# A change to a kernel

A Trainium2 kernel in Tile for eight cores. Each change is traced through the code before it is run; then its result is given, and at the end why.

## The inputs

From the reference program:

~~~python
kernel_name = 'mk_prb_d2_jaxref_r4_605626'
~~~

The reference program's inputs, by name, type and shape, before any split over the cores:

~~~text
L0_attn_x: bfloat16 [2, 2048, 256]
L0_attn_Wq: bfloat16 [256, 256]
L0_attn_bq: bfloat16 [256]
L0_attn_Wk: bfloat16 [256, 256]
L0_attn_bk: bfloat16 [256]
L0_attn_Wv: bfloat16 [256, 256]
L0_attn_bv: bfloat16 [256]
L0_attn_Wo: bfloat16 [256, 256]
L0_attn_bo: bfloat16 [256]
L0_ffn_router_w: bfloat16 [8, 256]
L0_ffn_w1: bfloat16 [8, 256, 512]
L0_ffn_w2: bfloat16 [8, 512, 256]
L1_attn_Wq: bfloat16 [256, 256]
L1_attn_bq: bfloat16 [256]
L1_attn_Wk: bfloat16 [256, 256]
L1_attn_bk: bfloat16 [256]
L1_attn_Wv: bfloat16 [256, 256]
L1_attn_bv: bfloat16 [256]
L1_attn_Wo: bfloat16 [256, 256]
L1_attn_bo: bfloat16 [256]
L1_ffn_Wg: bfloat16 [8, 256]
L1_ffn_W1: bfloat16 [8, 512, 256]
L1_ffn_W2: bfloat16 [8, 256, 512]
L1_ffn_W3: bfloat16 [8, 512, 256]
~~~

## The kernel

This version passes the check below. Parts that the changes do not touch are left out, as marked.

~~~python
import numpy as np
import concourse.bass as bass
import concourse.tile as tile
from concourse import mybir
from concourse.libnrt import PhysicalAddress, get_dma_mask_from_physical, logical_to_physical_core_id
from concourse.kernels.custom_comms.mesh import (
    tile_mesh_allgather_device,
    tile_mesh_alltoall_device,
)
F32, F16, BF16 = mybir.dt.float32, mybir.dt.float16, mybir.dt.bfloat16
ALU, ACT, AX = mybir.AluOpType, mybir.ActivationFunctionType, mybir.AxisListType
ALL8 = ("core_a", "core_b", "hbm")
GROUPS = [list(range(8))]
NE, NT, CAP, KSEL = 8, 4, 64, 512
ROUNDS = 7
EPS = 1e-5
def input_shard_spec():
    return {
        "L0_attn_x": ("core_a", ("core_b", "hbm"), None),
        "L1_ffn_W1": (ALL8, None, None),
        "L1_ffn_W2": (ALL8, None, None),
        "L1_ffn_W3": (ALL8, None, None),
    }
def _consts():
# ... lines 25 to 32 left out
    step = np.tile(np.repeat(r, 9), (128, 1))
    c32 = np.concatenate([blk, hot, offs, doff, step], 1).astype(np.float32)
    freq = 1.0 / 10000.0 ** np.array([0.0, 2.0])
    pos = (np.arange(8)[:, None, None] % 4) * 512 + np.arange(4)[None, None, :] * 128 + p[None, :, None]
# ... lines 37 to 44 left out
def kernel(tc, ins, outs):
# ... lines 46 to 52 left out
    with ExitStack() as st:
        pool = lambda name, bufs, **k: st.enter_context(tc.tile_pool(name=name, bufs=bufs, **k))
# ... lines 55 to 59 left out
        psA = pool("psA", 2, space=bass.MemoryType.PSUM)
        psR = pool("psR", 2, space=bass.MemoryType.PSUM)
        psB = pool("psB", 2, space=bass.MemoryType.PSUM)
        psC = pool("psC", 2, space=bass.MemoryType.PSUM)
        def T(p, shape, dt, name, **k):
            return p.tile(shape, dt, name=name, **k)
        def after(inst, prev):
            tc.add_manual_dep(inst.ins, prev.ins.name, mybir.DependencyInfo(mybir.DependencyClass.NoSync, mybir.DependencyReason.DATA))
            return inst
        def preload(func, prev=None):
            inst = s.preload_act_table(func)
            if prev is not None:
                after(inst, prev)
            return inst
# ... lines 74 to 97 left out
        def load_expert(e):
            sy.dma_start(out=w1s[:, e], in_=rsh(ins["L0_ffn_w1"][e]))
            sy.dma_start(out=w2s[:, e], in_=rsh(ins["L0_ffn_w2"][e]))
# ... lines 101 to 130 left out
        iott = T(cst, [128, CAP], F16, "iott")
        def diag(o, i, op=ALU.is_equal):
            g.affine_select(out=o[:], in_=i[:], pattern=[[1, 128]], compare_op=op, fill=0.0, base=0, channel_multiplier=-1)
        g.memset(onesb[:], 1.0)
# ... lines 135 to 142 left out
        def late_constants():
            g.memset(onesft[:], 1.0)
            diag(identft, onesft)
            g.memset(z512[:], 1.0 / 512)
            g.memset(phalf[:], 0.5)
            g.tensor_copy(out=hotc[:], in_=hot9)
        hotc = T(cst, [128, 9], F16, "hotc")
        ident, tri, ones, iota, identf, onesf = identt[:], trit[:], onest[:], iott[:], identft[:], onesft[:]
        def ln_stats(src):
            stats = T(sm, [128, 6], F32, "stats", bufs=4)
            v.bn_stats(out=stats[:], in_=src)
            return stats
        def ln_aggr(mv, i, stats):
            v.bn_aggr(out=mv[:, i, :], in_=stats[:])
        def ln_root(mv, rstd, i0, n):
            rs = rstd[:, i0 : i0 + n]
            v.tensor_scalar(out=rs, in0=mv[:, i0 : i0 + n, 1], scalar1=EPS, scalar2=None, op0=ALU.add)
            g.tensor_tensor(out=rs, in0=rs, in1=nhalf[:, 0:n], op=ALU.pow)
        def ln_bias(mv, rstd, i, n=1):
            nb = T(sm, [128, n], F32, "nb")
            v.scalar_tensor_tensor(out=nb[:], in0=mv[:, i : i + n, 0], scalar=-1.0, in1=rstd[:, i : i + n], op0=ALU.mult, op1=ALU.mult)
            return nb
        def ln_act(src, dst, nb, rstd, i, j=0):
            s.activation(out=dst[:, i, :], in_=src, func=ACT.Identity, scale=rstd[:, i : i + 1], bias=nb[:, j : j + 1])
        def ln_apply(src, dst, mv, rstd, i, eng):
            eng.tensor_scalar(out=dst[:, i, :], in0=src, scalar1=mv[:, i, 0:1], scalar2=rstd[:, i : i + 1], op0=ALU.subtract, op1=ALU.mult)
        def warm(n):
            pw = T(psC, [128, 4, 128], F32, "pw", tag="c")
            for _ in range(n):
                t.matmul(pw[:], lhsT=onesb[:], rhs=onesb[:].unsqueeze(1).to_broadcast([128, 4, 128]), start=True, stop=True)
        def transpose_pair(dst, src, i0, idn, dt, eng):
            pp = T(psC, [128, 2, 256], dt, "pp", tag="c")
            for ii in range(2):
                for k in range(2):
                    t.transpose(pp[:, k, ii * 128 : ii * 128 + 128], src[:, i0 + ii, k * 128 : k * 128 + 128], idn)
            return eng(dst[:, :, i0 * 128 : i0 * 128 + 256], pp[:])
        vcopy = lambda o, i: v.tensor_copy(out=o, in_=i)
        scopy = lambda o, i: s.copy(out=o, in_=i)
# ... lines 181 to 205 left out
        def new_slots():
            P = T(act, [128, NT, 8, CAP], F16, "P")
            Pw = T(act, [128, NT, 8, CAP], F16, "Pw")
            PT = T(act, [128, NT, 4, 128], F16, "PT")
            return P, Pw, PT
        def positions(mk, windowed, meanwhile=lambda: None):
            pp = T(psC, [128, NT, 8], F32, "ppos", tag="c")
            t.matmul(f2(pp[:]), lhsT=tri, rhs=f2(mk[:]), start=True, stop=not windowed)
            if windowed:
                t.matmul(pp[:, 1::2, :], lhsT=ones, rhs=mk[:, 0::2, :], start=False, stop=True)
            pos = T(act, [128, NT, 8], F16, "pos")
            pos0 = T(sm, [128, NT, 8], F32, "pos0")
            v.tensor_scalar(out=pos0[:], in0=mk[:], scalar1=-1.0, scalar2=1024.0, op0=ALU.add, op1=ALU.mult)
            meanwhile()
            v.tensor_tensor(out=pos[:], in0=pp[:], in1=pos0[:], op=ALU.add)
            return pos
        def onehot(P, pos, i0, n, eng):
            eng.tensor_tensor(out=P[:, i0 : i0 + n], in0=iota.unsqueeze(1).unsqueeze(1).to_broadcast([128, n, 8, CAP]), in1=pos[:, i0 : i0 + n].unsqueeze(3).to_broadcast([128, n, 8, CAP]), op=ALU.is_equal)
        def weighted(Pw, P, w, i0, n, eng):
            eng.tensor_tensor(out=Pw[:, i0 : i0 + n], in0=P[:, i0 : i0 + n], in1=w[:, i0 : i0 + n].unsqueeze(3).to_broadcast([128, n, 8, CAP]), op=ALU.mult)
        def slots_t(PT, Pw, i0):
            pt_ = T(psC, [128, 2, 4, 128], F16, "ppt1", tag="c")
            for ii in range(2):
                for q in range(4):
                    t.transpose(pt_[:, ii, q, :], Pw[:, i0 + ii, 2 * q : 2 * q + 2, :].rearrange("p e c -> p (e c)"), ident)
            scopy(PT[:, i0 : i0 + 2], pt_[:])
        ov = T(act, [128, 2, NT, 8], F32, "ov")
        ovi = T(cst, [1, 2], mybir.dt.int32, "ovi")
        def overflow(layer, pos):
            cnt = T(sm, [128, 1], F16, "cnt")
            v.tensor_scalar(out=ov[:, layer], in0=pos[:], scalar1=float(CAP), scalar2=0.0, op0=ALU.is_ge, op1=ALU.add, accum_out=cnt[:])
            def total():
                pn = T(psC, [1, 1], F32, "pn", tag="c")
                t.matmul(pn[:], lhsT=cnt[:], rhs=onest[:, 0:1], start=True, stop=True)
                return lambda: v.tensor_copy(out=ovi[:, layer : layer + 1], in_=pn[:])
            return total
        def overflowed(layer):
            return nc.values_load(ovi[:, layer : layer + 1], min_val=0, max_val=128 * NT * 8)
        def dense(layer, up, down):
            with tc.For_i(0, NE, 1) as e:
                hd = T(act, [128, 4, 512], F16, "hd", tag="ssb")
                for m in range(4):
                    up(bass.ds(e, 1), m, hd[:, m, :])
                for i in range(NT):
                    pd = T(psC, [128, 256], F32, "pd", tag="c")
                    for m in range(4):
                        t.matmul(pd[:], lhsT=hd[:, m, i * 128 : i * 128 + 128], rhs=down(bass.ds(e, 1), m), start=(m == 0), stop=(m == 3))
                    yd = T(rot, [128, 256], F32, "yd", tag="r")
                    v.tensor_scalar(out=yd[:], in0=pd[:], scalar1=ov[:, layer, i, bass.ds(e, 1)], scalar2=None, op0=ALU.mult)
                    t.matmul(res(i), lhsT=identf, rhs=yd[:], start=False, stop=True, skip_group_check=True)
# ... lines 256 to 268 left out
        def project0(i, on_act=False):
# ... lines 270 to 276 left out
            def finish():
                for po_, c0, c1 in ((pq, 0, 512), (pv, 512, 768)):
                    if on_act:
                        scopy(qkv[:, i, c0:c1], po_[:])
                    else:
                        v.tensor_tensor(out=qkv[:, i, c0:c1], in0=po_[:], in1=bqkv[:, c0:c1], op=ALU.add)
                rope(i)
            return finish
        def router_logits():
# ... lines 286 to 295 left out
            v.tensor_copy(out=wsums[:], in_=lgp[:, NT, :])
            v.tensor_tensor(out=mws[:], in0=wsums[:].unsqueeze(1).to_broadcast([128, NT, 8]), in1=mv0[:, :, 0:1].to_broadcast([128, NT, 8]), op=ALU.mult)
            v.tensor_tensor(out=lg[:], in0=lgp[:, 0:NT, :], in1=mws[:], op=ALU.subtract)
            for i in range(NT):
                v.max(out=top[:, i, :], in_=lg[:, i, :])
            v.tensor_tensor(out=mk0[:], in0=lg[:], in1=top[:, :, 1:2].to_broadcast([128, NT, 8]), op=ALU.is_ge)
            return lg, top
        def router_exp(lg, top):
            g.tensor_tensor(out=lg[:], in0=lg[:], in1=top[:, :, 0:1].to_broadcast([128, NT, 8]), op=ALU.subtract)
            g.tensor_tensor(out=lg[:], in0=lg[:], in1=rstd0[:].unsqueeze(2).to_broadcast([128, NT, 8]), op=ALU.mult)
            s.activation(out=lg[:], in_=lg[:], func=ACT.Exp)
        def router_weights(lg):
            v.tensor_tensor(out=lg[:], in0=lg[:], in1=mk0[:], op=ALU.mult)
            den = T(sm, [128, NT], F32, "den")
            v.reduce_sum(out=den[:], in_=lg[:], axis=AX.X)
            v.reciprocal(out=den[:], in_=den[:])
            v.tensor_scalar(out=den[:], in0=den[:], scalar1=64.0, scalar2=None, op0=ALU.mult)
            v.tensor_tensor(out=wr[:], in0=lg[:], in1=den[:].unsqueeze(2).to_broadcast([128, NT, 8]), op=ALU.mult)
        def kv_product():
            kvp = T(psC, [128, 2, 128], F32, "kvp", tag="c")
            for h in range(2):
                for i in range(NT):
                    t.matmul(kvp[:, h, :], lhsT=qkv[:, i, 512 + h * 128 : 640 + h * 128], rhs=qkv[:, i, 256 + h * 128 : 384 + h * 128], start=(i == 0), stop=(i == NT - 1))
            kvm = T(sm, [128, 2, 8, 16], F32, "kvm")
            for h in range(2):
                v.tensor_tensor(out=kvm[:, h], in0=kvp[:, h, :].rearrange("p (b j) -> p b j", j=16), in1=blk.unsqueeze(2).to_broadcast([128, 8, 16]), op=ALU.mult)
            kvc = T(act, [128, 2, 16], F32, "kvc")
            v.reduce_sum(out=kvc[:], in_=kvm[:].rearrange("p h b j -> p h j b"), axis=AX.X)
            tile_mesh_allgather_device(tc, kva[:], kvc[:].rearrange("p h j -> p (h j)"), "R p f -> S p R f", replica_groups=GROUPS)
        def own_expert(j):
            pp = T(psB, [128, 1024], BF16, "ppw", tag="b")
            if j < 2:
                for k in range(2):
                    for a in range(4):
                        t.transpose(pp[:, k * 512 + a * 128 : k * 512 + a * 128 + 128], n13[:, j, a, k * 128 : k * 128 + 128], identb[:])
            else:
                for k in range(4):
                    for a in range(2):
                        t.transpose(pp[:, k * 256 + a * 128 : k * 256 + a * 128 + 128], n2[:, a, k * 128 : k * 128 + 128], identb[:])
            s.copy(out=mine[:, j, :], in_=pp[:])
        def share_up():
            tile_mesh_allgather_device(tc, share13[:].rearrange("p r j f -> p r (j f)"), mine[:, 0:2].rearrange("p j f -> p (j f)"), "R p f -> S p R f", replica_groups=GROUPS, stream="w")
        def share_down():
            tile_mesh_allgather_device(tc, share2[:], mine[:, 2], "R p f -> S p R f", replica_groups=GROUPS, stream="v")
        bvt = T(cst, [128, 2], BF16, "bvt")
        sq = T(sm, [128, 2, 8], F32, "sq")
        nw = T(sm, [128, 1], F32, "nw")
        def layer1_biases():
            ptb = T(psC, [128, 6], BF16, "ptb", tag="c")
            t.transpose(ptb[:], b1r[:], identb[:6, :6])
            v.tensor_copy(out=bqk1[:], in_=ptb[:, 0:4])
            v.tensor_copy(out=bvt[:], in_=ptb[:, 4:6])
        def gate_weights():
            g.tensor_tensor(out=sq[:], in0=wrg[:, :, 8:16], in1=wrg[:, :, 8:16], op=ALU.mult)
            g.memset(wgrep[:], 0.0)
            for k in range(2):
                for hv in range(2):
                    g.tensor_copy(out=wgrep[:, k, hv, :, :, hv], in_=wrg[:, k, 8:16].unsqueeze(2).to_broadcast([128, 8, 8]))
        def layer1_prep():
            pbo = T(psC, [128, 256], F32, "pbo", tag="c")
            for h in range(2):
                t.matmul(pbo[:], lhsT=bvt[:, h : h + 1].to_broadcast([128, 128]), rhs=wo[:, 1, h, :], start=(h == 0), stop=(h == 1))
            v.tensor_tensor(out=bo1[:], in0=pbo[:], in1=bo2[:, 1, :], op=ALU.add)
            pnw = T(psC, [128, 8], F32, "pnw", tag="c")
            for k in range(2):
                t.matmul(pnw[:], lhsT=onesf, rhs=sq[:, k, :], start=(k == 0), stop=(k == 1))
            nw8 = T(sm, [128, 8], F32, "nw8")
            v.scalar_tensor_tensor(out=nw8[:], in0=pnw[:], scalar=16.2 * 16.2, in1=pc[:, 24:32], op0=ALU.mult, op1=ALU.mult, accum_out=nw[:])
            g.tensor_tensor(out=nw[:], in0=nw[:], in1=phalf[:], op=ALU.pow)
        def search_grid():
            v.tensor_scalar(out=steps[:].rearrange("p r q -> p (r q)"), in0=stepc, scalar1=nw[:, 0:1], scalar2=None, op0=ALU.mult)
            v.tensor_scalar(out=doffr[:], in0=doff, scalar1=nw[:, 0:1], scalar2=None, op0=ALU.mult)
            v.tensor_scalar(out=th[:, 0:1], in0=offs[:, 0:1], scalar1=-1.0, scalar2=nw[:, 0:1], op0=ALU.add, op1=ALU.mult)
        kvbd = T(sm, [128, 2, 8, 16], BF16, "kvbd")
        def kv_matrix():
            g.tensor_tensor(out=kva[:], in0=kva[:], in1=pc[:, 16:24].unsqueeze(2).to_broadcast([128, 8, 32]), op=ALU.mult)
            kvs = T(sm, [128, 2, 16], F32, "kvs")
            v.reduce_sum(out=kvs[:], in_=kva[:].rearrange("p r (h j) -> p h j r", h=2), axis=AX.X)
            for h in range(2):
                g.tensor_tensor(out=kvbd[:, h], in0=kvs[:, h, :].unsqueeze(1).to_broadcast([128, 8, 16]), in1=blk.unsqueeze(2).to_broadcast([128, 8, 16]), op=ALU.mult)
        def kv_out():
            pm = T(psC, [128, 2, 256], F32, "pm", tag="c")
            for h in range(2):
                t.matmul(pm[:, h, :], lhsT=kvbd[:, h].rearrange("p b j -> p (b j)"), rhs=wo[:, 0, h, :], start=True, stop=True)
            s.activation(out=mm[:], in_=pm[:], func=ACT.Copy, scale=0.25)
        def gather0(i):
            for k in range(2):
                pg = T((psA, psR)[k], [128, 8, CAP], F32, "pg", tag="ar"[k])
                t.matmul(pg[:].rearrange("p e c -> p (e c)"), lhsT=xn[:, i, k * 128 : k * 128 + 128], rhs=P0[:, i].rearrange("p e c -> p (e c)"), start=True, stop=True)
                (vcopy if (k, i) in ((0, 2), (1, 2)) else scopy)(xg0[:, k, :, i, :], pg[:])
        def up0(e):
            h0 = T(rot, [128, 4, NT * CAP], F16, "h0", bufs=4)
            for m2 in range(2):
                ph = T((psA, psR)[m2], [128, 2, NT * CAP], F32, "ph", tag="ar"[m2])
                for mi in range(2):
                    m = m2 * 2 + mi
                    for k in range(2):
                        t.matmul(ph[:, mi, :], lhsT=w1s[:, e, k, m * 128 : m * 128 + 128], rhs=xg0[:, k, e].rearrange("p i c -> p (i c)"), start=(k == 0), stop=(k == 1))
                r = T(rot, [128, 2, NT * CAP], F16, "r")
                s.activation(out=r[:], in_=ph[:], func=ACT.Relu, scale=0.125)
                v.tensor_tensor(out=h0[:, m2 * 2 : m2 * 2 + 2, :], in0=r[:], in1=r[:], op=ALU.mult)
            return h0
        def down0(q, hs, evac=(scopy, vcopy)):
            for i2 in range(2):
                py = T(psB, [128, 2, 256], F32, "py", tag="b")
                for ii in range(2):
                    i = i2 * 2 + ii
                    for m in range(4):
                        for ee in range(2):
                            last = t.matmul(py[ee * 64 : ee * 64 + 64, ii, :], lhsT=hs[ee][:, m, i * CAP : i * CAP + CAP], rhs=w2s[:, 2 * q + ee, m, :], start=(m == 0), stop=(m == 3))
                evac[i2](ysc0[:, q, i2 * 2 : i2 * 2 + 2, :], py[:])
            return last
        ET = mybir.EngineType
        ordered = {ET.PE, ET.DVE, ET.Activation, ET.Pool}
        with tc.manual_schedule(engines=ordered):
            warm(4)
            st = [ln_stats(x[:, 0, :]), ln_stats(x[:, 1, :])]
            transpose_pair(xT, x, 0, identb[:], BF16, scopy)
            ln_aggr(mv0, 0, st[0])
            ln_aggr(mv0, 1, st[1])
            st += [ln_stats(x[:, 2, :]), ln_stats(x[:, 3, :])]
            transpose_pair(xT, x, 2, identb[:], BF16, scopy)
            warm(1)
            pt = T(psB, [128, 2, 16], BF16, "pt", tag="b")
            for k in range(2):
                t.transpose(pt[:, k, :], rw[:, k * 128 : k * 128 + 128], identb[:16, :16])
# ... lines 422 to 424 left out
            v.tensor_copy(out=wrg[:], in_=pt[:])
            warm(1)
            nb = ln_bias(mv0, rstd0, 0, 4)
            lg, top = router_logits()
            for i in (0, 1, 3):
                ln_act(x[:, i, :], xn, nb, rstd0, i, i)
            warm(2)
            transpose_pair(xnT, xn, 0, ident, F16, scopy)
            pos = positions(mk0, False, lambda: ln_apply(x[:, 2, :], xn, mv0, rstd0, 2, v))
            warm(1)
            P0, Pw0, PT0 = new_slots()
            onehot(P0, pos, 0, 1, v)
            transpose_pair(xnT, xn, 2, ident, F16, scopy)
            onehot(P0, pos, 1, 1, v)
            gather0(0)
            onehot(P0, pos, 2, 1, v)
            gather0(1)
            fp = [project0(0, True)]
            onehot(P0, pos, 3, 1, v)
            total = overflow(0, pos)
            gather0(2)
            gather0(3)
            fp[0]()
            router_exp(lg, top)
            fp.append(project0(1))
            fp[1]()
            hs = [up0(0)]
            fp.append(project0(2))
            fp[2]()
            hs.append(up0(1))
            fp.append(project0(3, True))
            fp[3]()
            nxt = [up0(2)]
# ... lines 458 to 463 left out
            own_expert(0)
            nxt.append(up0(3))
            hs = nxt
            kv_product()
# ... lines 468 to 473 left out
            slots_t(PT0, Pw0, 0)
            nxt.append(up0(5))
            hs = nxt
            kv_matrix()
            gate_weights()
            for i0 in (0, 2):
                transpose_pair(qT, qkv, i0, ident, F16, scopy)
            layer1_biases()
            nxt = [up0(6)]
# ... lines 483 to 487 left out
            many = overflowed(0)
            nxt.append(up0(7))
            resb = [T(psR, [128, 2, 256], F32, "res%d" % j, tag="r") for j in range(2)]
            res = lambda i: resb[i // 2][:, i % 2, :]
            for j in range(2):
                t.matmul(resb[j][:], lhsT=identb[:], rhs=x[:, 2 * j : 2 * j + 2, :], start=True, stop=True)
                t.matmul(resb[j][:], lhsT=onesb[0:1, :], rhs=bo2[0:1, 0, :].unsqueeze(1).to_broadcast([1, 2, 256]), start=False, stop=True, skip_group_check=True)
            for i in range(NT):
                for h in range(2):
                    t.matmul(res(i), lhsT=qT[:, h, i * 128 : i * 128 + 128], rhs=mm[:, h, :], start=False, stop=True, skip_group_check=True)
                for q in range(3):
                    t.matmul(res(i), lhsT=PT0[:, i, q, :], rhs=ysc0[:, q, i, :], start=False, stop=True, skip_group_check=True)
            with tc.If(many > 0):
                def up(e, m, hd):
                    pu = T(psB, [128, 512], F32, "pu", tag="b")
                    for k in range(2):
                        t.matmul(pu[:], lhsT=w1s[:, e, k, m * 128 : m * 128 + 128].squeeze(1), rhs=xnT[:, k, :], start=(k == 0), stop=(k == 1))
                    r = T(rot, [128, 2, NT * CAP], F16, "r")
                    rf = r[:].rearrange("p a b -> p (a b)")
                    s.activation(out=rf, in_=pu[:], func=ACT.Relu, scale=0.125)
                    v.tensor_tensor(out=hd, in0=rf, in1=rf, op=ALU.mult)
                dense(0, up, lambda e, m: w2s[:, e, m, :].squeeze(1))
            down0(3, nxt, (scopy, scopy))
            for i in range(NT):
                t.matmul(res(i), lhsT=PT0[:, i, 3, :], rhs=ysc0[:, 3, i, :], start=False, stop=True, skip_group_check=True)
            own_expert(2)
            warm(4)
        xn1 = T(act, [128, NT, 256], F16, "xn1")
        x1T = T(act, [128, 2, 512], F16, "x1T", tag="xT")
        mv1 = T(act, [128, NT, 2], F32, "mv1")
        rstd1 = T(act, [128, NT], F32, "rstd1")
        sct = T(act, [128, NT, 8], F32, "sct")
        scs = T(act, [128, 256], F32, "scs")
        sce = T(act, [128, 256], F32, "sce")
        q1T = T(act, [128, 2, 512], F16, "q1T")
        k1T = T(act, [128, 2, 512], F16, "k1T")
# ... lines 524 to 530 left out
        def project(j, h, on_act):
            pq = T((psA, psB)[h], [128, 512], F32, "pq1", tag="ab"[h])
            for k in range(2):
                t.matmul(pq[:], lhsT=wqkv1[:, k, j * 256 + h * 128 : j * 256 + h * 128 + 128], rhs=x1T[:, k, :], start=(k == 0), stop=(k == 1))
            dst, bias = (q1T, k1T)[j], bqk1[:, j * 2 + h : j * 2 + h + 1]
            if on_act:
                s.activation(out=dst[:, h, :], in_=pq[:], func=ACT.Identity, bias=bias)
            else:
                v.tensor_scalar(out=dst[:, h, :], in0=pq[:], scalar1=bias, scalar2=None, op0=ALU.add)
        def project_v(i2):
            pv = T(psB, [128, 2, 256], F32, "pv1", tag="b")
            for ii in range(2):
                i = i2 * 2 + ii
                for k in range(2):
                    t.matmul(pv[:, ii, :], lhsT=x1T[:, k, i * 128 : i * 128 + 128], rhs=wqkv1[:, k, 512:768], start=(k == 0), stop=(k == 1))
            scopy(v1[:, i2 * 2 : i2 * 2 + 2, :, 0:32], pv[:].rearrange("p i (h d) -> p i h d", d=32))
        def scores(rg):
            ps = psl[rg] = T((psA, psB)[rg // 2], [128, NT, 2, 64], F32, "ps", tag="ab"[rg // 2])
            for i in range(NT):
                for hh in range(2):
                    for b in range(2):
                        tok = slice(i * 128 + b * 64, i * 128 + b * 64 + 64)
                        t.matmul(ps[b * 64 : b * 64 + 64, i, hh, :], lhsT=q1T[rg * 32 : rg * 32 + 32, hh, tok], rhs=k1T[rg * 32 : rg * 32 + 32, hh, tok], start=True, stop=True)
        def row_max(rg, half):
            ii = slice(half * 2, half * 2 + 2)
            v.tensor_reduce(out=nmx[:, rg, ii], in_=ssb[:, rg, ii], axis=AX.X, op=ALU.max)
            g.tensor_tensor(out=ssb[:, rg, ii], in0=ssb[:, rg, ii], in1=nmx[:, rg, ii].unsqueeze(3).to_broadcast([128, 2, 2, 64]), op=ALU.subtract)
        def exps(rg):
            s.activation(out=prob[:, rg], in_=ssb[:, rg], func=ACT.Exp, scale=sc8)
        def prob_t(rg):
            ppt = T(psA, [128, NT, 2, 64], F16, "ppt", tag="a")
            for i in range(NT):
                for hh in range(2):
                    for b in range(2):
                        pr = slice(b * 64, b * 64 + 64)
                        t.transpose(ppt[pr, i, hh, :], prob[pr, rg, i, hh, :], identt[pr, pr])
            return lambda eng: eng(PTp[:, rg], ppt[:])
        nmax = T(sm, [128, 2], F32, "nmax")
        ex = T(act, [128, 256], F32, "ex")
        junk = T(act, [128, 256], F32, "junk")
        thr = T(act, [128, 8, 1], F32, "thr")
        tl = T(act, [128, 8, 2], F32, "tl")
        oN = T(act, [128, NT, 256], F16, "oN")
        aT = T(act, [128, 2, 512], F16, "aT")
        mx2 = T(sm, [1, 1], F32, "mx2")
        mm2 = T(sm, [128, 1], F32, "mm2")
        z1 = T(sm, [128, 1], F32, "z1")
        def count(rd):
            c1 = T(sm, [128, 1], F16, "c1")
            v.tensor_scalar(out=junk[:], in0=sce[:], scalar1=th[:, rd : rd + 1], scalar2=32.0, op0=ALU.is_ge, op1=ALU.add, accum_out=c1[:])
            pcnt = T(psC, [128, 9], F32, "pcnt", tag="c")
            t.matmul(pcnt[:], lhsT=c1[:].to_broadcast([128, 128]), rhs=hotc[:], start=True, stop=True)
            v.tensor_tensor(out=steps[:, rd, 8:9], in0=th[:, rd : rd + 1], in1=doffr[:, rd : rd + 1], op=ALU.add)
            return pcnt
        def narrow(rd, pcnt):
            j9 = T(sm, [128, 9], F32, "j9")
            v.scalar_tensor_tensor(out=j9[:], in0=pcnt[:], scalar=float(KSEL + 512), in1=steps[:, rd, :], op0=ALU.is_ge, op1=ALU.mult, accum_out=th[:, rd + 1 : rd + 2])
        def attn_heads(i):
            po = T(psC, [128, 8, 33], F32, "po", tag="c")
            for hh in range(2):
                for rg in range(4):
                    h = hh * 4 + rg
                    for b in range(2):
                        pr = slice(b * 64, b * 64 + 64)
                        t.matmul(po[pr, h, :], lhsT=PTp[pr, rg, i, hh, :], rhs=v1[pr, i, h, :], start=True, stop=True)
            def finish():
                rz = T(sm, [128, 8], F32, "rz")
                v.reciprocal(out=rz[:], in_=po[:, :, 32])
                v.tensor_tensor(out=oN[:, i, :].rearrange("p (h d) -> p h d", d=32), in0=po[:, :, 0:32], in1=rz[:].unsqueeze(2).to_broadcast([128, 8, 32]), op=ALU.mult)
            return finish
        def attn_out(i):
            for h in range(2):
                t.matmul(res(i), lhsT=aT[:, h, i * 128 : i * 128 + 128], rhs=wo[:, 1, h, :], start=False, stop=True, skip_group_check=True)
        mk = T(act, [128, NT, 8], F16, "mk")
        wt = T(act, [128, NT, 8], F32, "wt")
        xg = T(act, [128, 2, 2, 8, CAP], F16, "xg1", tag="xg")
        ysc = T(act, [128, 2, 4, 256], F16, "ysc1", tag="ysc")
        fin = T(act, [128, NT, 256], BF16, "fin")
        every = T(wts, [128, 8, NT, 256], BF16, "every", tag="w1s")
        def gather(w):
            for k in range(2):
                pg = T((psA, psB)[k], [128, 8 * CAP], F32, "pg", tag="ab"[k])
                for i in (2 * w, 2 * w + 1):
                    t.matmul(pg[:], lhsT=xn1[:, i, k * 128 : k * 128 + 128], rhs=P[:, i].rearrange("p e c -> p (e c)"), start=(i == 2 * w), stop=(i == 2 * w + 1))
                (scopy if k else vcopy)(xg[:, w, k].rearrange("p e c -> p (e c)"), pg[:])
        def pair_up(w, q):
            pab = []
            for j in range(2):
                pa = T((psA, psB)[j], [128, 2, 4, CAP], F32, "pf%d" % j, tag="ab"[j])
                for ee in range(2):
                    e = 2 * q + ee
                    for m in range(4):
                        for k in range(2):
                            t.matmul(pa[:, ee, m, :], lhsT=share13[:, e, j, k * 512 + m * 128 : k * 512 + m * 128 + 128], rhs=xg[:, w, k, e, :], start=(k == 0), stop=(k == 1))
                pab.append(pa)
            sl = T(rot, [128, 2, 4, CAP], F32, "sl", bufs=2)
            s.activation(out=sl[:], in_=pab[0][:], func=ACT.Silu)
            h1 = T(rot, [128, 2, 4, CAP], F16, "h1")
            v.scalar_tensor_tensor(out=h1[:], in0=sl[:], scalar=1.0 / 64, in1=pab[1][:], op0=ALU.mult, op1=ALU.mult)
            return h1
        def pair_down(w, q, h1):
            py = T(psC, [128, 256], F32, "py1", tag="c")
            for k in range(4):
                for ee in range(2):
                    t.matmul(py[ee * 64 : ee * 64 + 64, :], lhsT=h1[:, ee, k, :], rhs=share2[:, 2 * q + ee, k * 256 : k * 256 + 256], start=(k == 0), stop=(k == 3))
            scopy(ysc[:, w, q, :], py[:])
        def scatter(i, q):
            t.matmul(res(i), lhsT=PT[:, i, q, :], rhs=ysc[:, i // 2, q, :], start=False, stop=True, skip_group_check=True)
        with tc.manual_schedule(engines=ordered):
            def store(i):
                v.tensor_tensor(out=fin[:, i, :], in0=res(i), in1=bo1[:], op=ALU.add)
            psr = T(psC, [128, 256], F32, "psr", tag="c")
            def gate(hv):
                for k in range(2):
                    t.matmul(psr[:], lhsT=wgrep[:, k, hv].rearrange("p e g h -> p (e g h)"), rhs=x1T[:, k, hv * 256 : hv * 256 + 256], start=(hv + k == 0), stop=(hv + k == 2))
            st = [ln_stats(res(i)) for i in (0, 1)]
            for i in (0, 1):
                ln_aggr(mv1, i, st[i])
            ln_root(mv1, rstd1, 0, 2)
            st += [ln_stats(res(i)) for i in (2, 3)]
            for i in (2, 3):
                ln_aggr(mv1, i, st[i])
            ln_root(mv1, rstd1, 2, 2)
            nb = ln_bias(mv1, rstd1, 0, 2)
            for i in (0, 1):
                ln_act(res(i), xn1, nb, rstd1, i, i)
            transpose_pair(x1T, xn1, 0, ident, F16, scopy)
            for i in (2, 3):
                ln_apply(res(i), xn1, mv1, rstd1, i, v)
            warm(1)
            transpose_pair(x1T, xn1, 2, ident, F16, vcopy)
            gate(0)
            gate(1)
            v.tensor_copy(out=scs[:], in_=psr[:])
            tile_mesh_alltoall_device(tc, sce[:], scs[:], "R (S q) t -> S (R q) t", {"q": 16}, replica_groups=GROUPS)
            share_down()
            project(1, 0, False)
            project(0, 0, True)
            g.memset(v1[:, :, :, 32:33], 1.0)
            project(0, 1, True)
            project(1, 1, True)
            pst = T(psC, [128, NT, 8], F32, "pst", tag="c")
            for i in range(NT):
                for k in range(2):
                    t.matmul(pst[:, i, :], lhsT=x1T[:, k, i * 128 : i * 128 + 128], rhs=wrg[:, k, 8:16], start=(k == 0), stop=(k == 1))
            scopy(sct[:], pst[:])
            def collect(rg):
                scores(rg)
                scopy(ssb[:, rg], psl[rg][:])
            rounds = count(0)
            v.tensor_reduce(out=mm2[:], in_=sce[:], axis=AX.X, op=ALU.max)
            collect(0)
            narrow(0, rounds)
            evac = {}
            for rd in range(1, ROUNDS):
                rounds = count(rd)
                if rd == 1:
                    row_max(0, 0)
                    collect(1)
                    pmx = T(psC, [1, 128], F32, "pmx", tag="c")
                    t.transpose(pmx[:], mm2[:], identf)
                if rd == 2:
                    row_max(0, 1)
                    collect(2)
                    exps(0)
                    v.tensor_reduce(out=mx2[:], in_=pmx[:], axis=AX.X, op=ALU.max)
                    project_v(0)
                if rd == 3:
                    row_max(1, 0)
                    collect(3)
                    pbc = T(psC, [128, 1], F32, "pbc", tag="c")
                    t.matmul(pbc[:], lhsT=onesf[0:1, :], rhs=mx2[:], start=True, stop=True)
                    row_max(1, 1)
                    evac[0] = prob_t(0)
                    project_v(1)
                if rd == 4:
                    v.tensor_scalar(out=nmax[:, 0:1], in0=pbc[:], scalar1=-1.0, scalar2=None, op0=ALU.mult)
                    row_max(2, 0)
                    exps(1)
                    evac[0](scopy)
                    row_max(2, 1)
                    evac[1] = prob_t(1)
                if rd == 5:
                    row_max(3, 0)
                    exps(2)
                    evac[1](scopy)
                    s.activation(out=ex[:], in_=sce[:], func=ACT.Exp, bias=nmax[:, 0:1])
                    evac[2] = prob_t(2)
                    row_max(3, 1)
                if rd == 6:
                    exps(3)
                    evac[2](scopy)
                    evac[3] = prob_t(3)
                    evac[3](scopy)
                narrow(rd, rounds)
            lo = th[:, ROUNDS : ROUNDS + 1]
            tile_mesh_allgather_device(tc, thr[:], lo, "R p f -> S p R f", replica_groups=GROUPS)
            v.scalar_tensor_tensor(out=junk[:], in0=sce[:], scalar=lo, in1=ex[:], op0=ALU.is_ge, op1=ALU.mult, accum_out=z1[:])
            pz = T(psC, [128, 1], F32, "pz", tag="c")
            t.matmul(pz[:], lhsT=z512[:], rhs=z1[:], start=True, stop=True)
            heads = [attn_heads(0)]
            v.reciprocal(out=nmax[:, 1:2], in_=pz[:])
            tile_mesh_allgather_device(tc, tl[:], nmax[:], "R p f -> S p R f", replica_groups=GROUPS, stream="t")
            heads.append(attn_heads(1))
            for f in heads:
                f()
            warm(1)
            v.tensor_tensor(out=mk[:], in0=sct[:], in1=thr[:, :, 0].unsqueeze(1).to_broadcast([128, NT, 8]), op=ALU.is_ge)
            pos = positions(mk, True)
            total = overflow(1, pos)
            transpose_pair(aT, oN, 0, ident, F16, scopy)
            flag = total()
            warm(2)
            P, Pw, PT = new_slots()
            onehot(P, pos, 0, 1, v)
            flag()
            onehot(P, pos, 1, 1, v)
            bc = lambda j: tl[:, :, j].unsqueeze(1).to_broadcast([128, NT, 8])
            g.tensor_tensor(out=wt[:], in0=sct[:], in1=bc(0), op=ALU.add)
            g.tensor_scalar(out=wt[:], in0=wt[:], scalar1=0.0, scalar2=None, op0=ALU.min)
            wexp = s.activation(out=wt[:], in_=wt[:], func=ACT.Exp)
            preload(ACT.Silu, wexp)
            gather(0)
            g.tensor_tensor(out=wt[:], in0=wt[:], in1=bc(1), op=ALU.mult)
            g.tensor_tensor(out=ov[:, 1], in0=ov[:, 1], in1=wt[:], op=ALU.mult)
            many = overflowed(1)
            weighted(Pw, P, wt, 0, 2, g)
            warm(1)
            onehot(P, pos, 2, 1, v)
            with tc.If(many > 0):
                def up(e, m, hd):
                    pu = []
                    for j in range(2):
                        pu.append(T((psA, psB)[j], [128, 512], F32, "pu%d" % j, tag="ab"[j]))
                        for k in range(2):
                            t.matmul(pu[j][:], lhsT=share13[:, e, j, k * 512 + m * 128 : k * 512 + m * 128 + 128].squeeze(1), rhs=x1T[:, k, :], start=(k == 0), stop=(k == 1))
                    sl = T(rot, [128, 2, 4, CAP], F32, "sl", bufs=2)
                    sf = sl[:].rearrange("p a b c -> p (a b c)")
                    s.activation(out=sf, in_=pu[0][:], func=ACT.Silu)
                    v.scalar_tensor_tensor(out=hd, in0=sf, scalar=1.0 / 64, in1=pu[1][:], op0=ALU.mult, op1=ALU.mult)
                dense(1, up, lambda e, m: share2[:, e, m * 256 : m * 256 + 256].squeeze(1))
            h1 = pair_up(0, 0)
            onehot(P, pos, 3, 1, v)
            weighted(Pw, P, wt, 2, 2, g)
            work = [(w, q) for w in range(2) for q in range(4)]
            for n, (w, q) in enumerate(work):
                nxt = pair_up(*work[n + 1]) if n + 1 < len(work) else None
                if n == 0:
                    attn_heads(2)()
                if n == 1:
                    attn_heads(3)()
                    gather(1)
                if n == 2:
                    slots_t(PT, Pw, 0)
                if n == 3:
                    transpose_pair(aT, oN, 2, ident, F16, scopy)
                    for i in (0, 1):
                        attn_out(i)
                if n == 4:
                    for i in (0, 1):
                        for k in range(4):
                            scatter(i, k)
                    for i in (0, 1):
                        store(i)
                if n == 5:
                    slots_t(PT, Pw, 2)
                if n == 6:
                    for i in (2, 3):
                        attn_out(i)
                if n == 7:
                    for i in (2, 3):
                        for k in range(3):
                            scatter(i, k)
                pair_down(w, q, h1)
                h1 = nxt
            for i in (2, 3):
                scatter(i, 3)
            for i in (2, 3):
                store(i)
        ov = out.rearrange("b (c i p) d -> p (b c) i d", p=128, i=NT)
        eng = [mybir.EngineType.Pool, mybir.EngineType.SP]
        pieces = [(0, 2), (2, 3), (3, 4)]
        with tc.collective(replica_groups=GROUPS, shared_outs=[every[:]], sems=len(pieces)) as cc:
            for arm in tc.SwitchCoreId(eng, n=256):
                rank = arm.logical % 8
                ph8 = [logical_to_physical_core_id(arm.logical - rank + r, arm.node_id_4, trn_type="TRN2") for r in range(8)]
                masks = [get_dma_mask_from_physical(src_phys=ph8[r], dst_phys=ph8[0]) for r in range(8)]
                if rank:
                    pa_ = PhysicalAddress.from_phys(ph8[0])
                    for j, (a, c) in enumerate(pieces):
                        cc.remote_dma(every[:, rank, a:c, :], fin[:, a:c, :], remote_sem=cc.sems[j], dma_engine_mask=masks[rank], pid=pa_.pnc, routing_id=pa_.rid)
                else:
                    cc.wait_entry_barrier(synchronizes=[every[:]])
                    total = sum(bin(m).count("1") for m in masks[1:])
                    for j, (a, c) in enumerate(pieces):
                        cc.wait_inc(cc.sems[j], total, acquire=[every[:, :, a:c, :]])
                    for j, (a, c) in enumerate(pieces):
                        sy.dma_start(out=ov[:, 0, a:c], in_=fin[:, a:c, :])
                        for i in range(a, c):
                            sy.dma_start(out=ov[:, 1:8, i], in_=every[:, 1:8, i])
~~~

## The check

Each version is built for the chip and then run in the instruction-level simulator with its race detector on. The run must end, and the outputs must be finite and agree with the reference within bounds. A version can fail by a data race, a semaphore race, a deadlock, NaN or inf, wrong values, a read of memory that it has not written, or a refusal by the build. The simulator fills memory that was never written with NaN and refuses most reads of bytes that still belong to an earlier tile. Tile gives a tile its slot at its first write; tiles of one tag take their slots in the order in which the code first writes them, while other ready work may be reordered; a deadlock over slots is found when the kernel is built. The race detector takes semaphore waits and drains, with what follows from them, as order. Queue order serves between TensorE's matmuls and transposes, except in the row-tile case below; on another engine it does not order a compute instruction's write after an earlier compute instruction's read, whatever the distance. It also counts as data races, when nothing orders them, two engines on one PSUM bank and 32-partition quadrant, reads included; two matmuls from different row tiles of one tiling mode into one bank and quadrant; and two Pool instructions in which different Q7 cores both read or both write the same 16 partitions, the cores being counted from each operand's start partition. A wait on an engine's compute instruction covers its earlier compute instructions. Most reads of SBUF or PSUM bytes last written under another tensor's name are refused, padding included.

## Change 1, to the kernel above

~~~diff
--- before.py
+++ after.py
@@ -607,12 +607,13 @@
         ysc = T(act, [128, 2, 4, 256], F16, "ysc1", tag="ysc")
         fin = T(act, [128, NT, 256], BF16, "fin")
         every = T(wts, [128, 8, NT, 256], BF16, "every", tag="w1s")
-        def gather(w):
+        def gather(w, h, evac):
+            pgs = [T((psA, psB)[k], [128, 4 * CAP], F32, "pg", tag="ab"[k]) for k in range(2)]
+            for i in (2 * w, 2 * w + 1):
+                for k in range(2):
+                    t.matmul(pgs[k][:], lhsT=xn1[:, i, k * 128 : k * 128 + 128], rhs=P[:, i, 4 * h : 4 * h + 4].rearrange("p e c -> p (e c)"), start=(i == 2 * w), stop=(i == 2 * w + 1))
             for k in range(2):
-                pg = T((psA, psB)[k], [128, 8 * CAP], F32, "pg", tag="ab"[k])
-                for i in (2 * w, 2 * w + 1):
-                    t.matmul(pg[:], lhsT=xn1[:, i, k * 128 : k * 128 + 128], rhs=P[:, i].rearrange("p e c -> p (e c)"), start=(i == 2 * w), stop=(i == 2 * w + 1))
-                (scopy if k else vcopy)(xg[:, w, k].rearrange("p e c -> p (e c)"), pg[:])
+                evac[k](xg[:, w, k, 4 * h : 4 * h + 4].rearrange("p e c -> p (e c)"), pgs[k][:])
         def pair_up(w, q):
             pab = []
             for j in range(2):
@@ -648,18 +649,19 @@
                 ln_aggr(mv1, i, st[i])
             ln_root(mv1, rstd1, 0, 2)
             st += [ln_stats(res(i)) for i in (2, 3)]
+            nb = ln_bias(mv1, rstd1, 0, 1)
+            ln_act(res(0), xn1, nb, rstd1, 0)
             for i in (2, 3):
                 ln_aggr(mv1, i, st[i])
             ln_root(mv1, rstd1, 2, 2)
-            nb = ln_bias(mv1, rstd1, 0, 2)
-            for i in (0, 1):
-                ln_act(res(i), xn1, nb, rstd1, i, i)
+            ln_apply(res(1), xn1, mv1, rstd1, 1, v)
             transpose_pair(x1T, xn1, 0, ident, F16, scopy)
-            for i in (2, 3):
-                ln_apply(res(i), xn1, mv1, rstd1, i, v)
-            warm(1)
+            nb = ln_bias(mv1, rstd1, 3, 1)
+            ln_act(res(3), xn1, nb, rstd1, 3)
+            ln_apply(res(2), xn1, mv1, rstd1, 2, v)
+            gate(0)
+            project_v(0)
             transpose_pair(x1T, xn1, 2, ident, F16, vcopy)
-            gate(0)
             gate(1)
             v.tensor_copy(out=scs[:], in_=psr[:])
             tile_mesh_alltoall_device(tc, sce[:], scs[:], "R (S q) t -> S (R q) t", {"q": 16}, replica_groups=GROUPS)
@@ -677,86 +679,80 @@
             def collect(rg):
                 scores(rg)
                 scopy(ssb[:, rg], psl[rg][:])
-            rounds = count(0)
-            v.tensor_reduce(out=mm2[:], in_=sce[:], axis=AX.X, op=ALU.max)
-            collect(0)
-            narrow(0, rounds)
             evac = {}
-            for rd in range(1, ROUNDS):
+            for rd in range(ROUNDS):
                 rounds = count(rd)
+                if rd == 0:
+                    v.tensor_reduce(out=mm2[:], in_=sce[:], axis=AX.X, op=ALU.max)
+                    collect(0)
+                    collect(1)
+                    project_v(1)
                 if rd == 1:
-                    row_max(0, 0)
-                    collect(1)
                     pmx = T(psC, [1, 128], F32, "pmx", tag="c")
                     t.transpose(pmx[:], mm2[:], identf)
+                    collect(2)
+                    collect(3)
+                    v.tensor_reduce(out=mx2[:], in_=pmx[:], axis=AX.X, op=ALU.max)
                 if rd == 2:
-                    row_max(0, 1)
-                    collect(2)
-                    exps(0)
-                    v.tensor_reduce(out=mx2[:], in_=pmx[:], axis=AX.X, op=ALU.max)
-                    project_v(0)
-                if rd == 3:
-                    row_max(1, 0)
-                    collect(3)
+                    row_max(0, 0)
                     pbc = T(psC, [128, 1], F32, "pbc", tag="c")
                     t.matmul(pbc[:], lhsT=onesf[0:1, :], rhs=mx2[:], start=True, stop=True)
+                if rd == 3:
+                    row_max(0, 1)
+                    s.activation(out=nmax[:, 0:1], in_=pbc[:], func=ACT.Copy, scale=-1.0)
+                    s.activation(out=ex[:], in_=sce[:], func=ACT.Exp, bias=nmax[:, 0:1])
+                    exps(0)
+                if rd == 4:
+                    row_max(1, 0)
+                if rd == 5:
                     row_max(1, 1)
+                    exps(1)
                     evac[0] = prob_t(0)
-                    project_v(1)
-                if rd == 4:
-                    v.tensor_scalar(out=nmax[:, 0:1], in0=pbc[:], scalar1=-1.0, scalar2=None, op0=ALU.mult)
+                    evac[0](scopy)
+                if rd == 6:
                     row_max(2, 0)
-                    exps(1)
-                    evac[0](scopy)
-                    row_max(2, 1)
-                    evac[1] = prob_t(1)
-                if rd == 5:
-                    row_max(3, 0)
-                    exps(2)
-                    evac[1](scopy)
-                    s.activation(out=ex[:], in_=sce[:], func=ACT.Exp, bias=nmax[:, 0:1])
-                    evac[2] = prob_t(2)
-                    row_max(3, 1)
-                if rd == 6:
-                    exps(3)
-                    evac[2](scopy)
-                    evac[3] = prob_t(3)
-                    evac[3](scopy)
                 narrow(rd, rounds)
             lo = th[:, ROUNDS : ROUNDS + 1]
             tile_mesh_allgather_device(tc, thr[:], lo, "R p f -> S p R f", replica_groups=GROUPS)
+            row_max(2, 1)
+            exps(2)
+            evac[1] = prob_t(1)
+            evac[1](scopy)
+            row_max(3, 0)
+            row_max(3, 1)
             v.scalar_tensor_tensor(out=junk[:], in0=sce[:], scalar=lo, in1=ex[:], op0=ALU.is_ge, op1=ALU.mult, accum_out=z1[:])
+            evac[2] = prob_t(2)
+            evac[2](scopy)
+            exps(3)
             pz = T(psC, [128, 1], F32, "pz", tag="c")
             t.matmul(pz[:], lhsT=z512[:], rhs=z1[:], start=True, stop=True)
-            heads = [attn_heads(0)]
-            v.reciprocal(out=nmax[:, 1:2], in_=pz[:])
-            tile_mesh_allgather_device(tc, tl[:], nmax[:], "R p f -> S p R f", replica_groups=GROUPS, stream="t")
-            heads.append(attn_heads(1))
-            for f in heads:
-                f()
-            warm(1)
+            warm(4)
             v.tensor_tensor(out=mk[:], in0=sct[:], in1=thr[:, :, 0].unsqueeze(1).to_broadcast([128, NT, 8]), op=ALU.is_ge)
             pos = positions(mk, True)
             total = overflow(1, pos)
-            transpose_pair(aT, oN, 0, ident, F16, scopy)
             flag = total()
-            warm(2)
             P, Pw, PT = new_slots()
-            onehot(P, pos, 0, 1, v)
+            half = lambda i, h: v.tensor_tensor(out=P[:, i, 4 * h : 4 * h + 4], in0=iota.unsqueeze(1).to_broadcast([128, 4, CAP]), in1=pos[:, i, 4 * h : 4 * h + 4].unsqueeze(2).to_broadcast([128, 4, CAP]), op=ALU.is_equal)
+            half(0, 0)
             flag()
-            onehot(P, pos, 1, 1, v)
+            half(1, 0)
+            gather(0, 0, (scopy, scopy))
+            half(0, 1)
+            half(1, 1)
+            gather(0, 1, (vcopy, vcopy))
+            v.reciprocal(out=nmax[:, 1:2], in_=pz[:])
+            tile_mesh_allgather_device(tc, tl[:], nmax[:], "R p f -> S p R f", replica_groups=GROUPS, stream="t")
+            evac[3] = prob_t(3)
+            evac[3](scopy)
             bc = lambda j: tl[:, :, j].unsqueeze(1).to_broadcast([128, NT, 8])
             g.tensor_tensor(out=wt[:], in0=sct[:], in1=bc(0), op=ALU.add)
             g.tensor_scalar(out=wt[:], in0=wt[:], scalar1=0.0, scalar2=None, op0=ALU.min)
             wexp = s.activation(out=wt[:], in_=wt[:], func=ACT.Exp)
             preload(ACT.Silu, wexp)
-            gather(0)
             g.tensor_tensor(out=wt[:], in0=wt[:], in1=bc(1), op=ALU.mult)
             g.tensor_tensor(out=ov[:, 1], in0=ov[:, 1], in1=wt[:], op=ALU.mult)
             many = overflowed(1)
             weighted(Pw, P, wt, 0, 2, g)
-            warm(1)
-            onehot(P, pos, 2, 1, v)
             with tc.If(many > 0):
                 def up(e, m, hd):
                     pu = []
@@ -770,19 +766,23 @@
                     v.scalar_tensor_tensor(out=hd, in0=sf, scalar=1.0 / 64, in1=pu[1][:], op0=ALU.mult, op1=ALU.mult)
                 dense(1, up, lambda e, m: share2[:, e, m * 256 : m * 256 + 256].squeeze(1))
             h1 = pair_up(0, 0)
-            onehot(P, pos, 3, 1, v)
+            onehot(P, pos, 2, 2, v)
             weighted(Pw, P, wt, 2, 2, g)
             work = [(w, q) for w in range(2) for q in range(4)]
             for n, (w, q) in enumerate(work):
                 nxt = pair_up(*work[n + 1]) if n + 1 < len(work) else None
                 if n == 0:
+                    attn_heads(0)()
+                    attn_heads(1)()
+                if n == 1:
+                    gather(1, 0, (scopy, vcopy))
+                    gather(1, 1, (scopy, vcopy))
+                    transpose_pair(aT, oN, 0, ident, F16, scopy)
+                if n == 2:
                     attn_heads(2)()
-                if n == 1:
                     attn_heads(3)()
-                    gather(1)
-                if n == 2:
+                if n == 3:
                     slots_t(PT, Pw, 0)
-                if n == 3:
                     transpose_pair(aT, oN, 2, ident, F16, scopy)
                     for i in (0, 1):
                         attn_out(i)
~~~

### Trace

1. Hunks in order.
- `gather(w, h, evac)`: two [128, 256] fp32 `pg` tiles (psA tag "a", psB tag "b"), half of the experts, both k groups interleaved, engine per k passed in.
- LN1: `ln_act` for tokens 0 and 3, `ln_apply` for 1 and 2; `nb` is [128, 1] twice; `gate(0)` and `project_v(0)` move before the second x1T transpose; one `warm(1)` removed.
- Search loop: `range(ROUNDS)`; `collect` pairs in rounds 0 and 1, `project_v(1)` in round 0, `nmax[:, 0:1]` now by ScalarE, softmax pieces later and partly after the `thr` allgather.
- After the search: `warm(4)`, `half` one-hots, four half gathers in all, `reciprocal` of `pz` and the `tl` allgather later, `prob_t(3)` after the gathers.
- Tail: `onehot(P, pos, 2, 2, v)`; heads 0..3 moved to n=0 and n=2, the first aT transpose to n=1, where `gather(1, ..)` stays but in halves, `slots_t(PT, Pw, 0)` to n=3.

2. LN1 values. `ln_bias(mv1, rstd1, 0, 1)` comes after `ln_root(mv1, rstd1, 0, 2)`; `ln_act(res(0), xn1, nb, rstd1, 0)` uses j=0, so nb[:, 0:1]. `ln_bias(mv1, rstd1, 3, 1)` follows `ln_root(.., 2, 2)` and fills nb[:, 0:1], read with j=0 and rstd1[:, 3:4]. Tokens 0, 1 are normalised before `transpose_pair(x1T, xn1, 0, ..)`, tokens 2, 3 before the second. Values are right.

3. Do ScalarE and VectorE collide on a res bank? res(0) and res(1) share `resb[0]`; `ln_act(res(0))` reads it on ScalarE and `ln_apply(res(1))` on VectorE. The Trainium skill's PSUM page says that even read against read collides. Both accesses are to one tensor and one bank, and Tile's bank tracker serializes any same-bank pair of two engines within a tensor. The same holds for `res(3)`/`res(2)` in `resb[1]`. Closed by the tracker.

4. `gate(0)` split from `gate(1)`. start is true only for hv+k=0, stop only for 2, so the flags run T,F,F,F over `psr`. Between them PE writes pv1 (psB) and pp (another psC slot). A start clears bits only in its own bank, so psr's sum survives. psC: pp0 one slot, psr the other, pp2 takes pp0's slot after the ScalarE copy; `gate(1)` then needs the pp2 copy by `vcopy`, which needs nothing of psr. gate(0) reads x1T columns 0:256, written by the first pair. No cycle.

5. `project_v(0)` reads x1T columns 0:256 and writes v1[:, 0:2, :, 0:32]; the Pool memset of column 32 follows and touches other bytes. `project_v(1)` in round 0 reads 256:512, by then written. v1's allocation lies in lines left out; its first write moves earlier, but layer 0 is already behind it.

6. Search loop by hand. Round 0: pcnt0; scores(0), scores(1) take both psA slots, each copied by `scopy`; pv1 uses psB. Different row tiles (rg*32) go to different banks. Round 1: pcnt1, pmx on psC; scores(2), scores(3) in psB; `mx2` reads pmx after its transpose, issued before those scores. Round 2: pcnt2, pbc. Round 3: pcnt3 takes the slot freed by `narrow(2)`; ScalarE reads pbc, `ex` then reads nmax[:, 0:1]. Round 4: a slot is free. Round 6: `row_max(2, 0)` only. Never more than two live psC tiles.

7. Softmax order. exps(0) in round 3 follows both halves (rounds 2, 3). exps(1) in round 5 follows rounds 4 and 5. exps(2) follows (2,0) and (2,1). exps(3) follows (3,0), (3,1). Each `prob_t(rg)` follows its exps: 0 in round 5, then 1, 2, and 3 after the gathers. All are evacuated before the If, so PTp is full before `attn_heads(0)`. Layer 1's `hd` with tag "ssb" is written only after exps(3), the last read of ssb.

8. `s.activation(out=nmax[:, 0:1], in_=pbc[:], func=ACT.Copy, scale=-1.0)`: ScalarE may read fp32 PSUM and write SBUF; the value is minus the maximum as before. `ex` is written in round 3 and read by the z1 instruction after round 6.

9. Does `pz` block psC? pz is written, then `warm(4)`, `ppos` and `pn` need slots, and only after `half(1, 1)` and the second gather does `v.reciprocal(out=nmax[:, 1:2], in_=pz[:])` release it. With pz in one slot, pw takes the other; it has no reader and is released after its matmuls. Were slots handed out strictly in rotation, ppos would wait for pz; but the reciprocal stands behind `v.tensor_tensor(out=pos[:], in0=pp[:] ..)` in the held VectorE order, which would be a cycle. Tile's scheduler allocates from a free pool, so ppos gets pw's slot, and pn gets it again after the pos add. One slot suffices: pw, ppos, pn are strictly sequential. `flag()` reads pn before the reciprocal. This closes by the free pool, and is the tightest place.

10. `half(i, h)`: out, in0, in1 are all [128, 4, 64]; iota and pos broadcasts match. `half(0,0)`, `half(1,0)` precede gather(0, 0), which reads P[:, 0:2, 0:4]; the other two precede gather(0, 1). In gather, groups k=0 and k=1 are in different banks; start at i=2w, stop at i=2w+1. N=256 fp32 fits a bank. xg halves 0:4 and 4:8 are both written for w=0 before pair_up(0, 0). `weighted(Pw, P, wt, 0, 2, g)` reads fully written P[:, 0:2].

11. psA after the search: ppt(1), ppt(2), pg(0,0), pg(0,1), ppt(3), each evacuated in an order that matches the engine queues: ScalarE has the two copies of gather(0,0) before `evac[3](scopy)`. No cycle.

12. Collectives keep the order alltoall, share_down, thr, tl. thr needs only `lo`; the row_max work behind it feeds no peer's thr. tl needs z1, pz and the reciprocal, none waiting for a peer beyond thr. Nothing circular among cores.

13. `onehot(P, pos, 2, 2, v)`: operands [128, 2, 8, 64], three free dims, which a three-operand VectorE pattern holds. It precedes `weighted(.., 2, 2, g)` and gather(1, ..).

14. Tail. n=0: heads 0, 1 write oN[:, 0:2]. n=1: gather(1,0) waits in "a"/"b" for pair_up(0,1)'s tiles, gather(1,1) for pair_up(0,2)'s; their Silu and VectorE product were queued before. aT columns 0:256 are made. n=2: heads 2, 3. n=3: nxt = pair_up(1, 0) reads xg[:, 1], complete; slots_t(0), aT 256:512, attn_out(0), (1). n=4: scatter reads PT[:, 0:2] and ysc[:, 0, 0..3], from pair_down at n=0..3. n=5..7 unchanged. All reads have writers.

15. Weighing. No value, access or wait fault was found. The riskiest new access is the long-held pz in a two-slot pool; it closes by slots coming from the free pool while pw, ppos and pn follow each other. The shared res banks close by the per-tensor bank tracker. Tags in left-out lines leave some doubt. The forecast is a pass.

Verdict before the run: it passes the check (chance of passing: 82 in 100).

### Result

The version passed the check.

## Why change 1 passed

A near version deadlocked:

~~~text
concourse.bass_interp.DeadlockException: Deadlock detected!
Tile pmx_1145 (needed by I-1146, InstMatmult from kernel.py::691) is waiting for a slot of tag 'c' of pool 'psC' (bufs=2); all of that tag's slots are held by pcnt_1142, pst_1081.
If the tiles on a line above must be live at the same time, raise bufs= for their tag or give some of them another tag.
Core 0, ins I-1148, InstMatmult from kernel.py::553 deadlocked waiting for instruction I-1146, InstMatmult from kernel.py::691 to start in instruction I-1148
Core 0, ins I-1149, InstMatmult from kernel.py::553 deadlocked waiting for instruction I-1148, InstMatmult from kernel.py::553 to start in instruction I-1149
[cut]
~~~

From that version to this one:

~~~diff
--- before.py
+++ after.py
@@ -676,4 +676,5 @@
                 for k in range(2):
                     t.matmul(pst[:, i, :], lhsT=x1T[:, k, i * 128 : i * 128 + 128], rhs=wrg[:, k, 8:16], start=(k == 0), stop=(k == 1))
+            scopy(sct[:], pst[:])
             def collect(rg):
                 scores(rg)
@@ -693,5 +694,4 @@
                     collect(3)
                     v.tensor_reduce(out=mx2[:], in_=pmx[:], axis=AX.X, op=ALU.max)
-                    scopy(sct[:], pst[:])
                 if rd == 2:
                     row_max(0, 0)
~~~

The place on which the two versions part is round 1 of the search, where `pcnt` and `pmx` must both hold a slot of tag 'c' of `psC` (bufs=2). `narrow(1)`, which releases `pcnt`, stands behind `v.tensor_reduce(out=mx2[:], in_=pmx[:], ...)` in the scheduled VectorE order, so `pcnt` cannot give way before `pmx` is written. The other slot must therefore be free. `scopy(sct[:], pst[:])`, standing directly after the `pst` matmuls and before any `collect`, frees it: it needs nothing from the search.

The near version put that copy into round 1, after `collect(2)` and `collect(3)`. The message shows the result: `pmx_1145`, needed by I-1146, waits while `pcnt_1142` and `pst_1081` hold both slots. The copy that would free `pst` stood behind the copies of those scores on ScalarE. Those scores stand behind the `pmx` transpose on TensorE; I-1148 waiting for I-1146 is likely the first of them. So neither slot can be released.

The rule comes from the message: a tile needs a free slot of its tag. Which queued reader frees the slot comes from the code. Tile found the cycle while building the near version, so nothing of it reached a chip.

The trace in hindsight. The forecast was right. Step 6 came nearest the deciding place: it counts the two live tiles of round 1 and has `mx2` read `pmx` after its transpose. It never names `pst` or `scopy(sct[:], pst[:])`, without which its "Never more than two live psC tiles" would count three. Step 9, on `pz`, rests on slots coming from a free pool; the pass settles that doubt for this build, and the shared-bank doubt of step 3 for the simulator. Step 5 on `v1` and step 7 on `ssb` lean on allocations in left-out lines.

To carry over. When collects or reductions are regrouped in a manually scheduled loop over a two-slot PSUM tag, list every tile still unread on entry, and check that its releasing copy is queued ahead of work that waits for a tile of that tag for which the other slot cannot come free.
